# Attention score trees for the shared units: GpSimd keeps three add levels, VectorE does the final sums under a new semaphore

A Trainium2 kernel in raw Bass, reviewed for correctness before it was run.

## The reference

~~~python
import numpy as np
import jax
import jax.numpy as jnp
def _softmax(x, axis=-1):
    return jax.nn.softmax(x, axis=axis)
def _gelu(x):
    return jax.nn.gelu(x, approximate=True)
def _silu(x):
    return jax.nn.silu(x)
def _sigmoid(x):
    return jax.nn.sigmoid(x)
def _layernorm(x, axis=-1, eps=1e-05):
    m = jnp.mean(x, axis=axis, keepdims=True)
    v = jnp.var(x, axis=axis, keepdims=True)
    return (x - m) / jnp.sqrt(v + eps)
def _scatter_add(tgt, idx, src, axis=0):
    return tgt.at[idx].add(src)
def _segment_sum(src, seg, n):
    return jax.ops.segment_sum(src, seg, n)
kernel_name = 'mk_vit_tower_d1_tok_img256_r4_9e0397'
def setup_inputs(seed: int=0):
    np.random.seed(seed)
    _w = jnp.asarray
    def _rec_inputs():
        import jax
        import jax.numpy as jnp
        _rk = jax.random.key(seed)
        x = -0.00040386 + 0.999972 * jax.random.normal(jax.random.fold_in(_rk, 1), (64, 128, 64, 3), jnp.float32)
        return x
    x = _rec_inputs()
    def _L0_tok_setup():
        import jax, jax.numpy as jnp
        import numpy as np
        B, T, J, LAT = (128, 128, 64, 64)
        EPS = 1e-05
        def layernorm(x, g, b):
            m = jnp.mean(x, axis=-1, keepdims=True)
            v = jnp.var(x, axis=-1, keepdims=True)
            return (x - m) * jax.lax.rsqrt(v + EPS) * g + b
        def conv2d(x, w, b, pad):
            y = jax.lax.conv_general_dilated(x, w, window_strides=(1, 1), padding=pad, dimension_numbers=('NCHW', 'OIHW', 'NCHW'))
            return y + b[None, :, None, None]
        key = jax.random.key(seed)
        ks = jax.random.split(key, 10)
        s = 0.02
        return {'x': jax.random.normal(ks[0], (B, T, J, 3), dtype=jnp.float32), 'ln0_g': jnp.ones((J * 3,), jnp.float32), 'ln0_b': jnp.zeros((J * 3,), jnp.float32), 'ln1_g': jnp.ones((J * 2,), jnp.float32), 'ln1_b': jnp.zeros((J * 2,), jnp.float32), 'conv1_w': jax.random.normal(ks[1], (T, T, 5, 3), jnp.float32) * s, 'conv1_b': jnp.zeros((T,), jnp.float32), 'conv2_w': jax.random.normal(ks[2], (T, T, 5, 2), jnp.float32) * s, 'conv2_b': jnp.zeros((T,), jnp.float32), 'conv3_w': jax.random.normal(ks[3], (2 * T, T, 5, 2), jnp.float32) * s, 'conv3_b': jnp.zeros((2 * T,), jnp.float32), 'out_w': jax.random.normal(ks[4], (2 * J, LAT), jnp.float32) * s, 'out_b': jnp.zeros((LAT,), jnp.float32)}
    _L0_tok_all = _L0_tok_setup()
    _L0_tok_in = {k: v for k, v in _L0_tok_all.items() if k in ('ln0_g', 'ln0_b', 'ln1_g', 'ln1_b', 'conv1_w', 'conv1_b', 'conv2_w', 'conv2_b', 'conv3_w', 'conv3_b', 'out_w', 'out_b')}
    del _L0_tok_all
    def _L0_attn_setup():
        import jax, jax.numpy as jnp
        import numpy as np
        D_MODEL = 64
        N_HEAD = 8
        def _l1_scores(q, k):
            scale = 1.0 / np.sqrt(q.shape[-1]).astype(np.float32)
            q_sbhw = q.transpose(1, 0, 2, 3)
            def one_query(qs):
                return -jnp.sum(jnp.abs(qs[:, None, :, :] - k), axis=-1) * scale
            s = jax.lax.map(one_query, q_sbhw)
            return s.transpose(1, 0, 2, 3)
        key = jax.random.key(seed)
        ks = jax.random.split(key, 3)
        b, t = (4, 250)
        x = jax.random.normal(ks[0], (b, t, D_MODEL), jnp.float32)
        wqv_w = 0.005 * jax.random.normal(ks[1], (3 * N_HEAD * D_MODEL, D_MODEL), jnp.float32)
        wqv_b = jnp.zeros((3 * N_HEAD * D_MODEL,), jnp.float32)
        wk = 0.005 * jnp.ones((N_HEAD, D_MODEL), jnp.float32)
        fanin_w = 0.005 * jax.random.normal(ks[2], (D_MODEL, D_MODEL), jnp.float32)
        fanin_b = jnp.zeros((D_MODEL,), jnp.float32)
        return dict(x=x, wqv_w=wqv_w, wqv_b=wqv_b, wk=wk, fanin_w=fanin_w, fanin_b=fanin_b)
    _L0_attn_all = _L0_attn_setup()
    _L0_attn_in = {k: v for k, v in _L0_attn_all.items() if k in ('wqv_w', 'wqv_b', 'wk', 'fanin_w', 'fanin_b')}
    del _L0_attn_all
    def _L0_ffn_setup():
        import jax, jax.numpy as jnp
        import numpy as np
        B, K, D = (128, 16, 64)
        E = 32
        H = int(D * 0.25)
        key = jax.random.key(seed)
        ks = jax.random.split(key, 7)
        d_rs = D ** (-0.5)
        h_rs = H ** (-0.5)
        x = jax.random.normal(ks[0], (B, K, D), dtype=jnp.float32)
        router_w = jax.random.uniform(ks[1], (E, D), jnp.float32, -d_rs, d_rs)
        router_b = jax.random.uniform(ks[2], (E,), jnp.float32, -d_rs, d_rs)
        W1 = jax.random.uniform(ks[3], (E, D, H), jnp.float32, -h_rs, h_rs)
        b1 = jax.random.uniform(ks[4], (E, H), jnp.float32, -h_rs, h_rs)
        W2 = jax.random.uniform(ks[5], (E, H, D), jnp.float32, -d_rs, d_rs)
        b2 = jax.random.uniform(ks[6], (E, D), jnp.float32, -d_rs, d_rs)
        return {'x': x, 'router_w': router_w, 'router_b': router_b, 'W1': W1, 'b1': b1, 'W2': W2, 'b2': b2}
    _L0_ffn_all = _L0_ffn_setup()
    _L0_ffn_in = {k: v for k, v in _L0_ffn_all.items() if k in ('router_w', 'router_b', 'W1', 'b1', 'W2', 'b2')}
    del _L0_ffn_all
    return {'x': x, 'L0_tok_ln0_g': _L0_tok_in['ln0_g'], 'L0_tok_ln0_b': _L0_tok_in['ln0_b'], 'L0_tok_ln1_g': _L0_tok_in['ln1_g'], 'L0_tok_ln1_b': _L0_tok_in['ln1_b'], 'L0_tok_conv1_w': _L0_tok_in['conv1_w'], 'L0_tok_conv1_b': _L0_tok_in['conv1_b'], 'L0_tok_conv2_w': _L0_tok_in['conv2_w'], 'L0_tok_conv2_b': _L0_tok_in['conv2_b'], 'L0_tok_conv3_w': _L0_tok_in['conv3_w'], 'L0_tok_conv3_b': _L0_tok_in['conv3_b'], 'L0_tok_out_w': _L0_tok_in['out_w'], 'L0_tok_out_b': _L0_tok_in['out_b'], 'L0_attn_wqv_w': _L0_attn_in['wqv_w'], 'L0_attn_wqv_b': _L0_attn_in['wqv_b'], 'L0_attn_wk': _L0_attn_in['wk'], 'L0_attn_fanin_w': _L0_attn_in['fanin_w'], 'L0_attn_fanin_b': _L0_attn_in['fanin_b'], 'L0_ffn_router_w': _L0_ffn_in['router_w'], 'L0_ffn_router_b': _L0_ffn_in['router_b'], 'L0_ffn_W1': _L0_ffn_in['W1'], 'L0_ffn_b1': _L0_ffn_in['b1'], 'L0_ffn_W2': _L0_ffn_in['W2'], 'L0_ffn_b2': _L0_ffn_in['b2']}
def reference(x, L0_tok_ln0_g, L0_tok_ln0_b, L0_tok_ln1_g, L0_tok_ln1_b, L0_tok_conv1_w, L0_tok_conv1_b, L0_tok_conv2_w, L0_tok_conv2_b, L0_tok_conv3_w, L0_tok_conv3_b, L0_tok_out_w, L0_tok_out_b, L0_attn_wqv_w, L0_attn_wqv_b, L0_attn_wk, L0_attn_fanin_w, L0_attn_fanin_b, L0_ffn_router_w, L0_ffn_router_b, L0_ffn_W1, L0_ffn_b1, L0_ffn_W2, L0_ffn_b2):
    import jax
    import jax.numpy as jnp
    def _L0_tok_ref(x, ln0_g, ln0_b, ln1_g, ln1_b, conv1_w, conv1_b, conv2_w, conv2_b, conv3_w, conv3_b, out_w, out_b):
        import jax, jax.numpy as jnp
        import numpy as np
        B, T, J, LAT = (128, 128, 64, 64)
        EPS = 1e-05
        def layernorm(x, g, b):
            m = jnp.mean(x, axis=-1, keepdims=True)
            v = jnp.var(x, axis=-1, keepdims=True)
            return (x - m) * jax.lax.rsqrt(v + EPS) * g + b
        def conv2d(x, w, b, pad):
            y = jax.lax.conv_general_dilated(x, w, window_strides=(1, 1), padding=pad, dimension_numbers=('NCHW', 'OIHW', 'NCHW'))
            return y + b[None, :, None, None]
        b, t, j, d = x.shape
        h = layernorm(x.reshape(b, t, j * 3), ln0_g, ln0_b).reshape(b, t, j, 3)
        h = jax.nn.relu(conv2d(h, conv1_w, conv1_b, ((2, 2), (1, 1))))
        h = layernorm(h.reshape(b, t, j * 3), ln0_g, ln0_b).reshape(b, t, j, 3)
        h = jax.nn.relu(conv2d(h, conv2_w, conv2_b, ((2, 2), (0, 0))))
        h = layernorm(h.reshape(b, t, j * 2), ln1_g, ln1_b).reshape(b, t, j, 2)
        h = jax.nn.relu(conv2d(h, conv3_w, conv3_b, ((2, 2), (0, 0))))
        h = h.reshape(b, 2 * t, j)
        res = jnp.concatenate([h[:, :t, :], h[:, t:, :]], axis=2)
        res = layernorm(res, ln1_g, ln1_b)
        return res @ out_w + out_b
    def _L0_attn_ref(x, wqv_w, wqv_b, wk, fanin_w, fanin_b):
        import jax, jax.numpy as jnp
        import numpy as np
        D_MODEL = 64
        N_HEAD = 8
        def _l1_scores(q, k):
            scale = 1.0 / np.sqrt(q.shape[-1]).astype(np.float32)
            q_sbhw = q.transpose(1, 0, 2, 3)
            def one_query(qs):
                return -jnp.sum(jnp.abs(qs[:, None, :, :] - k), axis=-1) * scale
            s = jax.lax.map(one_query, q_sbhw)
            return s.transpose(1, 0, 2, 3)
        b, t, d = x.shape
        h = N_HEAD
        v = (x @ wqv_w.T + wqv_b).reshape(b, t, 3 * h, d)
        q, vf, vb = (v[:, :, :h], v[:, :, h:2 * h], v[:, :, 2 * h:])
        k = x[:, :, None, :] * wk[None, None]
        a = _l1_scores(q, k)
        a = jnp.concatenate([a, jnp.zeros((b, 1, t, h), a.dtype)], axis=1)
        a = jax.nn.softmax(a, axis=1)[:, :t]
        bf = jnp.einsum('bsdh,bshw->bdhw', a, vf)
        bb = jnp.einsum('bdsh,bshw->bdhw', a, vb)
        o = (bf + bb).sum(axis=2).reshape(b, t, d)
        y = o * jax.nn.sigmoid(1.702 * o)
        y = y @ fanin_w.T + fanin_b
        return x + y
    def _L0_ffn_ref(x, router_w, router_b, W1, b1, W2, b2):
        import jax, jax.numpy as jnp
        import numpy as np
        B, K, D = (128, 16, 64)
        E = 32
        H = int(D * 0.25)
        xf = x.reshape(-1, D)
        logits = xf @ router_w.T + router_b
        idx = jnp.argmax(logits, axis=-1)
        w1t = jnp.take(W1, idx, axis=0)
        h = jnp.einsum('nd,ndh->nh', xf, w1t) + jnp.take(b1, idx, axis=0)
        h = jax.nn.relu(h)
        w2t = jnp.take(W2, idx, axis=0)
        out = jnp.einsum('nh,nhd->nd', h, w2t) + jnp.take(b2, idx, axis=0)
        out = jax.nn.relu(out)
        return out.reshape(x.shape)
    h = _L0_tok_ref(x, L0_tok_ln0_g, L0_tok_ln0_b, L0_tok_ln1_g, L0_tok_ln1_b, L0_tok_conv1_w, L0_tok_conv1_b, L0_tok_conv2_w, L0_tok_conv2_b, L0_tok_conv3_w, L0_tok_conv3_b, L0_tok_out_w, L0_tok_out_b)
    h = h + _L0_attn_ref(_layernorm(h, axis=-1), L0_attn_wqv_w, L0_attn_wqv_b, L0_attn_wk, L0_attn_fanin_w, L0_attn_fanin_b)
    h = h + _L0_ffn_ref(_layernorm(h, axis=-1), L0_ffn_router_w, L0_ffn_router_b, L0_ffn_W1, L0_ffn_b1, L0_ffn_W2, L0_ffn_b2)
    return h
_drawn_inputs = setup_inputs
def setup_inputs(seed=0):
    import zlib
    import numpy as np
    out = dict(_drawn_inputs(seed))
    spreads = {'L0_tok_ln0_g': (1.0, 0.2),
     'L0_tok_ln0_b': (0.0, 0.1),
     'L0_tok_ln1_g': (1.0, 0.2),
     'L0_tok_ln1_b': (0.0, 0.1),
     'L0_tok_conv1_b': (0.0, 0.1),
     'L0_tok_conv2_b': (0.0, 0.1),
     'L0_tok_conv3_b': (0.0, 0.1),
     'L0_tok_out_b': (0.0, 0.1),
     'L0_attn_wqv_b': (0.0, 0.685),
     'L0_attn_wk': (0.004999999888241291, 0.6),
     'L0_attn_fanin_b': (0.0, 0.1)}
    factors = {'L0_attn_wqv_w': 8.0, 'L0_attn_fanin_w': 5.469, 'L0_ffn_b1': 4.026}
    for name, (base, spread) in spreads.items():
        noise = np.random.default_rng([zlib.crc32(name.encode()), seed]).standard_normal(out[name].shape)
        drawn = base * np.exp(spread * noise) if base else spread * noise
        out[name] = jnp.asarray(drawn.astype(out[name].dtype))
    for name, factor in factors.items():
        out[name] = (out[name] * factor).astype(out[name].dtype)
    return out
~~~

## The kernel before

This version passed the check below.

Parts that the change does not touch are left out, as marked.

~~~python
from contextlib import ExitStack
import concourse.bass as bass
from concourse import mybir
F32 = mybir.dt.float32
BF16 = mybir.dt.bfloat16
ALU = mybir.AluOpType
ACT = mybir.ActivationFunctionType
AX = mybir.AxisListType
T = 128
J = 64
LAT = 64
HEADS = 8
HW = HEADS * LAT
E, HID = 32, 16
EPS = 1e-5
SB = 16
CHUNKS = T // SB
RING = 4
SLOTS = 2 * CHUNKS * HEADS
NOT_CHOSEN = -1e30
SHARED = [(2, 5), (3, 5), (2, 5), (1, 5), (2, 5), (1, 5), (2, 5), (0, 2, 4, 6),
          (), (1, 5), (2, 5), (1, 5), (2, 5), (1, 4, 5, 6), (2, 5), (0, 2, 4, 6)]
assert len(SHARED) == 2 * CHUNKS and all(len(x) % 2 == 0 and HEADS - 1 not in x for x in SHARED)
A_PAIR = sum(len(x) for x in SHARED)
TREES = A_PAIR // 2
D_PAIR = SLOTS - A_PAIR
PLACES = 3
GROUPS = 3
assert TREES % GROUPS == 0
LEVELS = 6
def shared(slot):
    return slot % HEADS in SHARED[slot // HEADS]
D_BEFORE = [sum(not shared(x) for x in range(s)) for s in range(SLOTS + 1)]
A_BEFORE = [sum(shared(x) for x in range(s)) for s in range(SLOTS + 1)]
class Steps:
    def __init__(self, names):
        self.names = names.split()
    def after(self, n, name):
        return n * len(self.names) + (self.names.index(name) + 1)
TOK_PE = Steps("conv1 conv2 conv3 turn out")
TOK_ACT = Steps("relu1 relu2 relu3a relu3b turned")
LN = "stat{0}0 stat{0}1 wait{0} aggr{0}0 aggr{0}1 eps{0} "
LN_APPLY = "gain{0}0 gain{0}1 shift{0}0 shift{0}1 "
TOK_DVE = Steps("".join(LN.format(x) + LN_APPLY.format(x) for x in "abc") + LN.format("d") + "norm0 norm1 h")
TOK_POOL = Steps("rstda rstdb rstdc rstdd")
NORM_DVE = Steps("stat0 stat1 wait aggr0 aggr1 eps x0 x1")
NORM_POOL = Steps("rstd hx")
NORM_PE = Steps("turn")
NORM_ACT = Steps("turned0 turned")
HAND_ACT = Steps("xT hx")
K_POOL = Steps("k rest1 part3")
K_ACT = Steps("part1 part2 kTa kTb")
K_PE = Steps("kTa kTb")
Q_PE = Steps("q")
Q_ACT = Steps("qpart1 qpart2")
Q_DVE = Steps("qrest1")
Q_POOL = Steps("qpart3")
AT_PE = Steps("vf vb turna turnb pv")
AT_ACT = Steps("vf vb exp0 exp1 exp2 exp3 exp4 exp5 exp6 exp7 scale0 scale1 scale2 scale3 scale4 scale5 scale6 scale7 turneda turnedb half tanh")
AT_DVE = Steps("den rden sum gate")
EX_PE = Steps("fan turn route turnoh hida hidb out back")
EX_DVE = Steps("h2 stat0 stat1 wait aggr0 aggr1 eps x0 x1 max eq rev max2 noh result")
EX_POOL = Steps("rstd")
EX_ACT = Steps("turned0 turned noh oh relua relub relu0 relu")
def spread(slot, at, length, count):
    return [n for n in range(count) if at + n * length // count == slot]
KQ_AT = dict(k=0, part1=11, rest1=12, part2=24, part3=25, kTa=44, kTb=46, q=10, qpart1=11, qrest1=14,
             qpart2=16, qpart3=16)
AT_AT = dict(vf=2, vb=3, exp=8, exp_len=9, den=19, scale=19, scale_len=7, turna=25, turnb=27, pv=30, pv_len=8,
             half=36, sum=37, tanh=43, gate=41)
SECOND = 66
EX_AT = dict(fan=43, h2=42, rstd=47, x=50, turn=52, route=55, pick=56, turnoh=58, hida=60, hidb=63, out=65, back=72)
NORM_AT = dict(stat=19, rstd=20, x=30, turn=42, hx=53)
HAND_AT = dict(xT=31, hx=46)
TOK_AT = dict(a=2, conv1=14, len1=15, b=35, conv2=46, len2=10, c=58, conv3=70, len3=22, d=91, turn=103,
              out=104, root=0, gap=9)
def vit_tower(nc, a, out):
    PAIRS = a["x"].shape[0] // 2
    x_v = a["x"].rearrange("b t f -> t b f")
    out_v = out.rearrange("b t w -> t b w")
    with ExitStack() as ctx:
        def sb(name, shape, dt=F32):
            return ctx.enter_context(nc.sbuf_tensor(name, shape, dt))
        def sem(name):
            return ctx.enter_context(nc.semaphore(name))
# ... lines 86 to 133 left out
        kparts = sb("kparts", [T, HEADS, 2, 3, 32], BF16)
        kT = sb("kT", [T, 2, HEADS, 2, T], BF16)
        qrest = sb("qrest", [T, HW])
        qparts = sb("qparts", [T, 2, 3, HW], BF16)
        flat = sb("flat", [T, RING, SB, HW], BF16)
        absd = sb("absd", [T, GROUPS, 2, 2, SB, 32])
        S = sb("S", [T, 2, HEADS, T])
        P = sb("P", [T, HEADS, 2, T])
        den = sb("den", [T, HEADS])
        den1 = sb("den1", [T, HEADS])
        rden = sb("rden", [T, HEADS])
        v = sb("v", [T, HEADS, 2, LAT])
        o_half = sb("o_half", [T, T])
        o = sb("o", [T, T])
# ... lines 148 to 160 left out
        result = sb("result", [T, 2, LAT])
        psU = ctx.enter_context(nc.psum_tensor("psU", [T, PLACES, 2, SB, 32], F32))
        psC = ctx.enter_context(nc.psum_tensor("psC", [T, 512], F32))
        psZ = ctx.enter_context(nc.psum_tensor("psZ", [T, 512], F32))
        psZb = psZ[:, :].bitcast(BF16)
        loaded_first = sem("loaded_first")
        loaded = sem("loaded")
        ready = sem("ready")
        filled = sem("filled")
        zeroed = sem("zeroed")
        x_in = sem("x_in")
        stored = sem("stored")
        flat_in = [sem(f"flat_in{n}") for n in range(RING)]
        d_made = sem("d_made")
        d_done = sem("d_done")
        a_made = sem("a_made")
        a_abs = sem("a_abs")
        a_tree = sem("a_tree")
        tok_pe, tok_act, tok_dve, tok_pool = (sem("tok_" + e) for e in ("pe", "act", "dve", "pool"))
        norm_pe, norm_act, norm_dve, norm_pool = (sem("norm_" + e) for e in ("pe", "act", "dve", "pool"))
        hand_act = sem("hand_act")
        keys_pe, keys_act, keys_pool = (sem("keys_" + e) for e in ("pe", "act", "pool"))
        queries_pe, queries_act, queries_dve, queries_pool = (sem("queries_" + e) for e in ("pe", "act", "dve", "pool"))
        at_pe, at_act, at_dve = (sem("at_" + e) for e in ("pe", "act", "dve"))
        ex_pe, ex_act, ex_dve, ex_pool = (sem("ex_" + e) for e in ("pe", "act", "dve", "pool"))
        first = [(ident, a["ident"]), (ln0g, a["ln0g"]), (ln0b, a["ln0b"]), (w1, a["w1"]), (b1, a["b1"])]
        weights = [
            (w2, a["w2"]), (b2, a["b2"]), (ln1g, a["ln1g"]), (ln1b, a["ln1b"]), (w3, a["w3"]), (b3, a["b3"]),
            (ln1g_col, a["ln1g_col"]), (ln1b_col, a["ln1b_col"]), (wout, a["wout"]), (bout, a["bout"]),
            (wk, a["wk"]), (rank, a["rank"]), (we2, a["we2"]),
        ]
        parts_of = [
            (wqv[0:65, :], a["wqv"]), (wfan[0:65, :], a["wfan"]), (wroute[0:65, :], a["wroute"]),
            (we1[0:65, :], a["we1"]), (we1[96:128, :], a["shut"]), (be2[0:E, :], a["be2"]),
        ]
        READY = 15
        FIRST = 16 * len(first)
        LOADED = 16 * (len(weights) + len(parts_of))
        block = ctx.enter_context(nc.Block())
        def program(eng, prologue, iteration, epilogue):
            prologue()
            iteration(0, late=False)
            with eng.Fori(1, PAIRS - 2) as i:
                iteration(i)
            iteration(PAIRS - 2, tokens=False)
            iteration(PAIRS - 1, tokens=False, ahead=False)
            epilogue()
        @block.sync
        def _(sp):
            sp.dma_start(xin[:, :, :], x_v[:, 0:2, :]).then_inc(x_in, 16)
            for dst, src in first:
                sp.dma_start(dst[:], src).then_inc(loaded_first, 16)
            for dst, src in weights:
                sp.dma_start(dst[:], src).then_inc(loaded, 16)
            sp.wait_ge(zeroed, 1)
            for dst, src in parts_of:
                sp.dma_start(dst, src).then_inc(loaded, 16)
            def load_x(p):
                sp.wait_ge(tok_dve, TOK_DVE.after(p - 1, "gaina1"))
                sp.dma_start(xin[:, :, :], x_v[:, bass.ds(2 * p, 2), :]).then_inc(x_in, 16)
            def load_flat(batch, b, c):
                for part in range(3):
                    sp.dma_start(flat[96 + part:97 + part, c % RING, :, :],
                                 qparts[SB * c:SB * c + SB, b, part, :]).then_inc(flat_in[c % RING], 16)
            def store(p):
                sp.wait_ge(ex_dve, EX_DVE.after(p, "result"))
                sp.dma_start(out_v[:, bass.ds(2 * p, 2), :], result[:, :, :]).then_inc(stored, 16)
            def prologue():
                load_x(1)
                sp.wait_ge(queries_pool, Q_POOL.after(0, "qpart3"))
                for c in range(RING):
                    load_flat(0, 0, c)
            def iteration(i, late=True, tokens=True, ahead=True):
                if tokens:
                    load_x(i + 2)
                for j in range(2 * CHUNKS):
                    c = j + RING
                    if c < 2 * CHUNKS or ahead:
                        sp.wait_ge(d_made, D_PAIR * i + D_BEFORE[HEADS * (j + 1)])
                        load_flat(2 * i + c // CHUNKS, c // CHUNKS % 2, c % CHUNKS)
                    if j == 10 and late:
                        store(i - 1)
            def epilogue():
                store(PAIRS - 1)
                sp.wait_ge(stored, 16 * PAIRS)
            program(sp, prologue, iteration, epilogue)
        @block.tensor
        def _(pe):
# ... lines 249 to 253 left out
            def unit(i, slot):
# ... lines 255 to 259 left out
                if hd == 0:
                    pe.wait_ge(flat_in[c % RING], 48 * (4 * i + (slot // HEADS) // RING + 1))
                if slot % 64 == 64 - RING * HEADS and not (isinstance(i, int) and 2 * i + b + 1 == 2 * PAIRS):
                    pe.wait_ge(queries_pool, Q_POOL.after(2 * i + b + 1, "qpart3"))
# ... lines 264 to 269 left out
                elif shared(before):
                    pe.wait_ge(a_abs, A_PAIR * j + A_BEFORE[before + 1])
                else:
                    pe.wait_ge(d_done, D_PAIR * j + D_BEFORE[before + 1])
# ... lines 274 to 347 left out
            def attend(p, b, slot):
# ... lines 349 to 356 left out
                for n, name in enumerate(("turna", "turnb")):
                    if slot == AT_AT[name]:
                        take_bank(at_act, AT_ACT.after(g, ("turneda", "turnedb")[n]))
                        pe.wait_ge(at_act, AT_ACT.after(g, ("scale3", "scale7")[n]))
                        for m in range(4):
                            mm = nc.tensor.transpose(psZ[:, m * T:m * T + T], P[:, 4 * n + m, 0, :], ident[:, :])
                        mm.then_inc(at_pe, 1)
                for n in spread(slot, AT_AT["pv"], AT_AT["pv_len"], HEADS):
                    if n == 0:
                        take_bank(at_dve, AT_DVE.after(g, "sum"))
                        pe.wait_ge(at_act, AT_ACT.after(g, "turnedb"))
                    mm = nc.tensor.matmul(psZ[:, 0:2 * T], v[:, n, :, :].rearrange("p a w -> p (a w)"),
                                          P[:, n, :, :].rearrange("p a t -> p (a t)"),
# ... lines 370 to 414 left out
            def prologue():
                pe.wait_ge(loaded_first, FIRST)
                pe.wait_ge(ready, READY)
                for s in range(SLOTS):
                    if s == TOK_AT["conv2"]:
                        pe.wait_ge(loaded, LOADED)
                    tok(0, s)
                for s in range(SLOTS):
                    norm(0, s)
                    kq(0, 0, s - SECOND)
                    tok(1, s)
            def iteration(i, late=True, tokens=True, ahead=True):
                if not isinstance(i, int) or i > 0:
                    if KQ_AT["kTb"] > AT_AT["pv"]:
                        bank[0] = (keys_act, K_ACT.after(2 * i, "kTb"))
                    else:
                        bank[0] = (at_dve, AT_DVE.after(2 * i - 2, "sum"))
                for s in range(SLOTS):
                    unit(i, s)
                    if late:
                        attend(i - 1, 1, s)
                    kq(i, 1, s)
                    if late:
                        experts(i - 1, s)
                    if ahead:
                        norm(i + 1, s)
                    attend(i, 0, s - SECOND)
                    if ahead:
                        kq(i + 1, 0, s - SECOND)
                    if tokens:
                        tok(i + 2, s)
            def epilogue():
                for s in range(SLOTS):
                    attend(PAIRS - 1, 1, s)
                    experts(PAIRS - 1, s)
            program(pe, prologue, iteration, epilogue)
        @block.scalar
        def _(act):
            def unit(i, slot):
                if not shared(slot):
                    return
                n = A_BEFORE[slot]
                act.wait_ge(a_made, A_PAIR * i + n + 1)
                if n % 2 == 0 and not (isinstance(i, int) and i == 0 and n < 2 * GROUPS):
                    act.wait_ge(a_tree, LEVELS * (TREES * i + n // 2 - (GROUPS - 1)))
                nc.scalar.activation(absd[:, n // 2 % GROUPS, n % 2], psU[:, slot % PLACES], ACT.Abs).then_inc(a_abs, 1)
            def tok(p, slot):
                if slot == TOK_AT["conv1"] + TOK_AT["len1"]:
                    act.wait_ge(tok_pe, TOK_PE.after(p, "conv1"))
                    nc.scalar.activation(y1[:, :, :], psC[:, 0:6 * J].rearrange("p (b f) -> p b f", b=2), ACT.Relu,
                                         bias=b1[:, 0:1]).then_inc(tok_act, 1)
                if slot == TOK_AT["conv2"] + TOK_AT["len2"]:
                    act.wait_ge(tok_pe, TOK_PE.after(p, "conv2"))
                    nc.scalar.activation(y2[:, :, :], psC[:, 0:4 * J].rearrange("p (b f) -> p b f", b=2), ACT.Relu,
                                         bias=b2[:, 0:1]).then_inc(tok_act, 1)
                if slot == TOK_AT["conv3"] + TOK_AT["len3"]:
                    act.wait_ge(tok_pe, TOK_PE.after(p, "conv3"))
                    for hf in range(2):
                        nc.scalar.activation(res[:, :, hf * J:hf * J + J],
                                             psC[:, hf * T:hf * T + T].rearrange("p (b j) -> p b j", b=2), ACT.Relu,
                                             bias=b3[:, hf:hf + 1]).then_inc(tok_act, 1)
                if slot == TOK_AT["turn"] + 1:
                    act.wait_ge(tok_pe, TOK_PE.after(p, "turn"))
# ... lines 478 to 480 left out
            def norm(p, slot):
                if slot == NORM_AT["turn"] + 1:
                    act.wait_ge(norm_pe, NORM_PE.after(p, "turn"))
                    if not (isinstance(p, int) and p == 0):
                        act.wait_ge(hand_act, HAND_ACT.after(p - 1, "xT"))
                    for b in range(2):
                        nc.scalar.activation(x1T[0:LAT, b * T:b * T + T], psZ[b * LAT:b * LAT + LAT, 0:T],
                                             ACT.Copy).then_inc(norm_act, 1)
            def hand(p, slot):
                if slot == HAND_AT["xT"]:
                    if not (isinstance(p, int) and p == 0):
                        act.wait_ge(at_pe, AT_PE.after(2 * p - 1, "vb"))
                    act.wait_ge(norm_act, NORM_ACT.after(p, "turned"))
                    nc.scalar.activation(x1T_late[0:LAT, :], x1T[0:LAT, :], ACT.Copy).then_inc(hand_act, 1)
                if slot == HAND_AT["hx"]:
                    if not (isinstance(p, int) and p == 0):
                        act.wait_ge(ex_dve, EX_DVE.after(p - 1, "h2"))
                    act.wait_ge(norm_pool, NORM_POOL.after(p, "hx"))
                    nc.scalar.activation(hx_late[:, :, :], hx[:, :, :], ACT.Copy).then_inc(hand_act, 1)
            def kq(p, b, slot):
# ... lines 501 to 507 left out
                for n, name in enumerate(("kTa", "kTb")):
                    if slot == KQ_AT[name] + 1:
                        act.wait_ge(keys_pe, K_PE.after(g, name))
                        if not (isinstance(p, int) and p == 0):
                            act.wait_ge(d_made, D_PAIR * (p - 1) + D_BEFORE[64 * (b + 1)])
                        nc.scalar.activation(kT[0:96, b, 4 * n:4 * n + 4, :, :].rearrange("p h a t -> p (h a t)"),
                                             psZb[0:96, 0:8 * T], ACT.Copy).then_inc(keys_act, 1)
                if slot == KQ_AT["qpart1"]:
                    act.wait_ge(queries_pe, Q_PE.after(g, "q"))
                    if not (isinstance(p, int) and p == 0):
                        act.wait_ge(flat_in[RING - 1], 48 * (4 * (p - 1) + 2 * b + 2))
                        act.wait_ge(flat_in[RING - 2], 48 * (4 * (p - 1) + 2 * b + 2))
                        act.wait_ge(flat_in[RING - 3], 48 * (4 * (p - 1) + 2 * b + 2))
                        act.wait_ge(flat_in[RING - 4], 48 * (4 * (p - 1) + 2 * b + 2))
                    nc.scalar.activation(qparts[:, b, 0, :], psZ[:, :], ACT.Copy).then_inc(queries_act, 1)
                if slot == KQ_AT["qpart2"]:
                    act.wait_ge(queries_dve, Q_DVE.after(g, "qrest1"))
                    nc.scalar.activation(qparts[:, b, 1, :], qrest[:, :], ACT.Copy).then_inc(queries_act, 1)
            def attend(p, b, slot):
                g = 2 * p + b
                for n, name in enumerate(("vf", "vb")):
                    if slot == AT_AT[name] + 1:
                        act.wait_ge(at_pe, AT_PE.after(g, name))
                        nc.scalar.activation(v[:, :, 1 - n, :], psZ[:, :].rearrange("p (h w) -> p h w", h=HEADS),
                                             ACT.Copy).then_inc(at_act, 1)
                for n in spread(slot, AT_AT["exp"], AT_AT["exp_len"], HEADS):
                    if n == 0:
                        act.wait_ge(d_done, D_PAIR * p + D_BEFORE[64 * (b + 1)])
                        act.wait_ge(a_tree, LEVELS * (TREES * p + A_BEFORE[64 * (b + 1)] // 2))
                    nc.scalar.activation(P[:, n, 0, :], S[:, b, n, :], ACT.Exp, scale=-1.0 / 8.0,
                                         accum_out=den[:, n:n + 1]).then_inc(at_act, 1)
                for n in spread(slot, AT_AT["scale"], AT_AT["scale_len"], HEADS):
                    if n == 0:
                        act.wait_ge(at_dve, AT_DVE.after(g, "rden"))
                    nc.scalar.activation(P[:, n, 0, :], P[:, n, 0, :], ACT.Copy, scale=rden[:, n:n + 1]).then_inc(at_act, 1)
                for n, name in enumerate(("turna", "turnb")):
                    if slot == AT_AT[name] + 1:
                        act.wait_ge(at_pe, AT_PE.after(g, name))
                        nc.scalar.activation(P[:, 4 * n:4 * n + 4, 1, :],
                                             psZ[:, :].rearrange("p (h t) -> p h t", h=4), ACT.Copy).then_inc(at_act, 1)
                if slot == AT_AT["half"]:
                    act.wait_ge(at_pe, AT_PE.after(g, "pv"))
                    if not (isinstance(g, int) and g == 0):
                        act.wait_ge(at_dve, AT_DVE.after(g - 1, "sum"))
                    nc.scalar.activation(o_half[0:LAT, :], psZ[LAT:2 * LAT, T:2 * T], ACT.Copy).then_inc(at_act, 1)
                if slot == AT_AT["tanh"]:
                    act.wait_ge(at_dve, AT_DVE.after(g, "sum"))
                    nc.scalar.activation(th[0:LAT, :], o[0:LAT, :], ACT.Tanh, scale=0.851).then_inc(at_act, 1)
            def experts(p, slot):
                if slot == EX_AT["turn"] + 1:
# ... lines 558 to 576 left out
            def prologue():
                act.wait_ge(loaded_first, FIRST)
                act.wait_ge(ready, READY)
                for s in range(SLOTS):
                    if s == TOK_AT["conv2"]:
                        act.wait_ge(loaded, LOADED)
                    tok(0, s)
                for s in range(SLOTS):
                    norm(0, s)
                    kq(0, 0, s - SECOND)
                    tok(1, s)
            def iteration(i, late=True, tokens=True, ahead=True):
                for s in range(SLOTS):
                    unit(i, s)
                    if late:
                        attend(i - 1, 1, s)
                    kq(i, 1, s)
                    if late:
                        experts(i - 1, s)
                    hand(i, s)
# ... lines 597 to 603 left out
            def epilogue():
                for s in range(SLOTS):
                    attend(PAIRS - 1, 1, s)
                    experts(PAIRS - 1, s)
            program(act, prologue, iteration, epilogue)
        @block.vector
        def _(dve):
            def unit(i, slot):
                if shared(slot):
                    return
                b, c, hd = slot // 64, slot // HEADS % CHUNKS, slot % HEADS
                n = D_BEFORE[slot]
                if slot % 64 == 0 and not (isinstance(i, int) and i == 0):
                    dve.wait_ge(at_act, AT_ACT.after(2 * i + b - 2, "exp7"))
                dve.wait_ge(d_made, D_PAIR * i + n + 1)
                nc.vector.tensor_reduce(S[:, b, hd, SB * c:SB * c + SB],
                                        psU[:, slot % PLACES].rearrange("p a s w -> p s a w"), AX.XY, ALU.add,
                                        apply_absolute_value=True).then_inc(d_done, 1)
            def stats(x, name, sm, after):
                for b in range(2):
                    nc.vector.bn_stats(st[name][:, b, :], x[:, b, :]).then_inc(sm, 1)
                dve.wait_ge(sm, after("stat1"))
                nc.vector.memset(spare[:, :], 0.0).then_inc(sm, 1)
                for b in range(2):
                    nc.vector.bn_aggr(mv[name][:, b, :], st[name][:, b, :]).then_inc(sm, 1)
                dve.wait_ge(sm, after("aggr1"))
                nc.vector.tensor_scalar_add(ve[name][:, :], mv[name][:, :, 1], EPS).then_inc(sm, 1)
            def affine(x, name, g, bb, dst, n, p):
                for b in range(2):
                    nc.vector.scalar_tensor_tensor(lt[:, b, 0:n], x[:, b, :], mv[name][:, b, 0:1], g[:, :],
                                                   ALU.subtract, ALU.mult).then_inc(tok_dve, 1)
                dve.wait_ge(tok_pool, TOK_POOL.after(p, "rstd" + name))
                for b in range(2):
                    dve.wait_ge(tok_dve, TOK_DVE.after(p, f"gain{name}{b}"))
                    nc.vector.scalar_tensor_tensor(dst[:, b, 2:2 + J, :].rearrange("p j w -> p (j w)"),
                                                   lt[:, b, 0:n], rstd[name][:, b:b + 1], bb[:, :],
                                                   ALU.mult, ALU.add).then_inc(tok_dve, 1)
            def tok(p, slot):
                def after(name):
                    return lambda s: TOK_DVE.after(p, s[:-1] + name + s[-1])
                if slot == TOK_AT["a"]:
                    dve.wait_ge(x_in, 16 * (p + 1))
                    if not (isinstance(p, int) and p == 0):
                        dve.wait_ge(tok_dve, TOK_DVE.after(p - 1, "h"))
                    stats(xin, "a", tok_dve, after("a"))
# ... lines 649 to 668 left out
                if slot == TOK_AT["out"] + 1:
# ... lines 670 to 672 left out
                    nc.vector.tensor_tensor(h[:, :, :], psC[:, 0:2 * LAT].rearrange("p (b w) -> p b w", b=2),
                                            bout[:, :, :], ALU.add).then_inc(tok_dve, 1)
            def norm(p, slot):
                if slot == NORM_AT["stat"]:
# ... lines 677 to 693 left out
            def attend(p, b, slot):
                g = 2 * p + b
                if slot == AT_AT["den"]:
                    dve.wait_ge(at_act, AT_ACT.after(g, "exp7"))
                    nc.vector.tensor_scalar_add(den1[:, :], den[:, :], 1.0).then_inc(at_dve, 1)
                    dve.wait_ge(at_dve, AT_DVE.after(g, "den"))
                    nc.vector.reciprocal(rden[:, :], den1[:, :]).then_inc(at_dve, 1)
                if slot == AT_AT["sum"]:
                    dve.wait_ge(at_act, AT_ACT.after(g, "half"))
                    if not (isinstance(g, int) and g == 0):
                        dve.wait_ge(at_dve, AT_DVE.after(g - 1, "gate"))
                    nc.vector.tensor_tensor(o[0:LAT, :], psZ[0:LAT, 0:T], o_half[0:LAT, :], ALU.add)\
                        .then_inc(at_dve, 1)
                if slot == AT_AT["gate"]:
                    dve.wait_ge(at_act, AT_ACT.after(g, "tanh"))
                    nc.vector.scalar_tensor_tensor(gT[0:LAT, b, :], th[0:LAT, :], 1.0, o[0:LAT, :],
                                                   ALU.add, ALU.mult).then_inc(at_dve, 1)
            def experts(p, slot):
                def done(name):
# ... lines 713 to 715 left out
                if slot == EX_AT["h2"]:
                    dve.wait_ge(ex_pe, EX_PE.after(p, "fan"))
                    dve.wait_ge(hand_act, HAND_ACT.after(p, "hx"))
                    nc.vector.scalar_tensor_tensor(h2[:, :, :], zl, 0.5, hx_late[:, :, :],
                                                   ALU.mult, ALU.add).then_inc(ex_dve, 1)
                    dve.wait_ge(ex_dve, done("h2"))
                    stats(h2, "e", ex_dve, done)
# ... lines 723 to 727 left out
                if slot == EX_AT["pick"]:
                    dve.wait_ge(ex_pe, EX_PE.after(p, "route"))
                    nc.vector.tensor_reduce(top[:, :], zr, AX.X, ALU.max).then_inc(ex_dve, 1)
                    dve.wait_ge(ex_dve, done("max"))
                    nc.vector.tensor_tensor(eq[:, :, :], zr, top[:, :].unsqueeze(2).broadcast_to([T, 2, E]),
# ... lines 733 to 735 left out
                    dve.wait_ge(ex_dve, done("rev"))
                    nc.vector.tensor_reduce(top2[:, :], rev[:, :, :], AX.X, ALU.max).then_inc(ex_dve, 1)
                    dve.wait_ge(ex_dve, done("max2"))
                    nc.vector.tensor_tensor(noh[:, :, :], rev[:, :, :], top2[:, :].unsqueeze(2).broadcast_to([T, 2, E]),
                                            ALU.is_lt).then_inc(ex_dve, 1)
                if slot == EX_AT["back"] + 1:
                    dve.wait_ge(ex_pe, EX_PE.after(p, "back"))
                    if not (isinstance(p, int) and p == 0):
                        dve.wait_ge(stored, 16 * p)
                    nc.vector.tensor_tensor(result[:, :, :], zl, h2[:, :, :], ALU.add).then_inc(ex_dve, 1)
            def prologue():
                for t in (c1in, c2in, c3in, xa, ohT):
# ... lines 748 to 761 left out
                def fill(part):
                    rows = slice(32 * part, 32 * part + 32)
                    nc.vector.tensor_copy(
                        flat[rows].rearrange("p r s (n w) -> p (r s n) w", w=32),
                        ident_b[rows, rows].unsqueeze(1).broadcast_to([32, RING * SB * HW // 32, 32])) \
                        .then_inc(filled, 1)
                dve.wait_ge(ready, READY)
                for s in range(SLOTS):
                    tok(0, s)
                    if s == TOK_AT["conv1"]:
                        fill(0)
                        dve.wait_ge(loaded, LOADED)
                    if s == TOK_AT["conv3"]:
                        fill(1)
                for s in range(SLOTS):
                    norm(0, s)
                    kq(0, 0, s - SECOND)
                    tok(1, s)
                    if s == TOK_AT["conv1"]:
                        fill(2)
            def iteration(i, late=True, tokens=True, ahead=True):
                for s in range(SLOTS):
                    unit(i, s)
                    if late:
                        attend(i - 1, 1, s)
                    kq(i, 1, s)
                    if late:
                        experts(i - 1, s)
                    if ahead:
                        norm(i + 1, s)
                    attend(i, 0, s - SECOND)
                    if ahead:
                        kq(i + 1, 0, s - SECOND)
                    if tokens:
                        tok(i + 2, s)
            def epilogue():
                for s in range(SLOTS):
                    attend(PAIRS - 1, 1, s)
                    experts(PAIRS - 1, s)
            program(dve, prologue, iteration, epilogue)
        @block.gpsimd
        def _(pool):
            def unit(i, slot):
                if not shared(slot) or A_BEFORE[slot] % 2 == 0:
                    return
                b, c, hd = slot // 64, slot // HEADS % CHUNKS, slot % HEADS
                n = A_BEFORE[slot]
                heads = SHARED[slot // HEADS]
                first = heads[heads.index(hd) - 1]
                buf = n // 2 % GROUPS
                base = LEVELS * (TREES * i + n // 2)
                pool.wait_ge(a_abs, A_PAIR * i + n + 1)
                t = absd[:, buf]
                lo, hi = (t[:, :, m].rearrange("p u s w -> p u (s w)") for m in range(2))
                nc.gpsimd.tensor_tensor(lo, lo, hi, ALU.add).then_inc(a_tree, 1)
                w = 32
                for level in range(1, LEVELS):
                    w //= 2
                    lo, hi = t[:, :, 0, :, 0:w], t[:, :, 0, :, w:2 * w]
                    dst = lo
                    if level == LEVELS - 1:
                        dst = S[:, b, first:hd + 1:hd - first, SB * c:SB * c + SB].unsqueeze(3)
                        if slot % 64 < 8 and not (isinstance(i, int) and i == 0):
                            pool.wait_ge(at_act, AT_ACT.after(2 * i + b - 2, "exp7"))
                    pool.wait_ge(a_tree, base + level)
                    nc.gpsimd.tensor_tensor(dst, lo, hi, ALU.add).then_inc(a_tree, 1)
            def root(name, dve_sem, value, pool_sem):
                pool.wait_ge(dve_sem, value)
                nc.gpsimd.tensor_tensor(rstd[name][:, :], ve[name][:, :], half[:, :], ALU.pow).then_inc(pool_sem, 1)
            def tok(p, slot):
                for name in "abcd":
                    if slot == TOK_AT[name] + TOK_AT["root"]:
                        root(name, tok_dve, TOK_DVE.after(p, "eps" + name), tok_pool)
            def norm(p, slot):
                if slot == NORM_AT["rstd"]:
                    root("n", norm_dve, NORM_DVE.after(p, "eps"), norm_pool)
                if slot == NORM_AT["hx"]:
                    pool.wait_ge(norm_dve, NORM_DVE.after(p, "x1"))
                    if not (isinstance(p, int) and p == 0):
                        pool.wait_ge(hand_act, HAND_ACT.after(p - 1, "hx"))
                    nc.gpsimd.tensor_tensor(hx[:, :, :], h[:, :, :], x1[:, :, :], ALU.add).then_inc(norm_pool, 1)
            def kq(p, b, slot):
                g = 2 * p + b
                if slot == KQ_AT["k"]:
                    pool.wait_ge(norm_dve, NORM_DVE.after(p, "x1"))
                    if not (isinstance(g, int) and g == 0):
                        pool.wait_ge(keys_pool, K_POOL.after(g - 1, "part3"))
                    nc.gpsimd.tensor_tensor(k[:, :, :, :].rearrange("p h a w -> p h (a w)"),
                                            x1[:, b, :].unsqueeze(1).broadcast_to([T, HEADS, LAT]),
                                            wk[:, :, :], ALU.mult).then_inc(keys_pool, 1)
                if slot == KQ_AT["rest1"]:
                    pool.wait_ge(keys_act, K_ACT.after(g, "part1"))
                    nc.gpsimd.tensor_tensor(k[:, :, :, :], k[:, :, :, :], kparts[:, :, :, 0, :],
                                            ALU.subtract).then_inc(keys_pool, 1)
                if slot == KQ_AT["part3"]:
                    pool.wait_ge(keys_act, K_ACT.after(g, "part2"))
                    nc.gpsimd.tensor_tensor(kparts[:, :, :, 2, :], k[:, :, :, :], kparts[:, :, :, 1, :],
                                            ALU.subtract).then_inc(keys_pool, 1)
                if slot == KQ_AT["qpart3"]:
                    pool.wait_ge(queries_act, Q_ACT.after(g, "qpart2"))
                    nc.gpsimd.tensor_tensor(qparts[:, b, 2, :], qrest[:, :], qparts[:, b, 1, :],
                                            ALU.subtract).then_inc(queries_pool, 1)
            def experts(p, slot):
                if slot == EX_AT["rstd"]:
                    root("e", ex_dve, EX_DVE.after(p, "eps"), ex_pool)
            def prologue():
                pool.wait_ge(ready, READY)
                for s in range(SLOTS):
                    if s == TOK_AT["conv2"]:
                        pool.wait_ge(loaded, LOADED)
                    tok(0, s)
                for s in range(SLOTS):
                    norm(0, s)
                    kq(0, 0, s - SECOND)
                    tok(1, s)
            def iteration(i, late=True, tokens=True, ahead=True):
                for s in range(SLOTS):
                    unit(i, s)
# ... lines 880 to 928 left out
def kernel(**inputs):
# ... lines 930 to 934 left out
    aps = {name: nc.dram_tensor("in_" + name, v.shape, mb.dt.from_np(v.dtype), kind="ExternalInput").ap()
           for name, v in arrays.items()}
    out = nc.dram_tensor("out_h", (arrays["x"].shape[0], T, LAT), F32, kind="ExternalOutput").ap()
# ... lines 938 to 941 left out
~~~

## The change

The pairs of units whose absolute values ScalarE writes to `absd` were folded from 64 values to one by six GpSimd adds. GpSimd now does three adds, down to eight values, and VectorE finishes each pair with one `tensor_reduce` into `S`. That reduce is issued `LAST_AFTER` = 8 slots after the pair's second unit, so VectorE seldom waits for the tree. A new semaphore `a_done` counts finished pairs and replaces `a_tree` where ScalarE reuses a group of `absd` or starts the exponentials.

~~~diff
--- before.py
+++ after.py
@@ -26,9 +26,10 @@
 D_PAIR = SLOTS - A_PAIR
 PLACES = 3
 GROUPS = 3
 assert TREES % GROUPS == 0
-LEVELS = 6
+LEVELS = 3
+LAST_AFTER = 8
 def shared(slot):
     return slot % HEADS in SHARED[slot // HEADS]
 D_BEFORE = [sum(not shared(x) for x in range(s)) for s in range(SLOTS + 1)]
 A_BEFORE = [sum(shared(x) for x in range(s)) for s in range(SLOTS + 1)]
@@ -175,8 +176,9 @@
         d_done = sem("d_done")
         a_made = sem("a_made")
         a_abs = sem("a_abs")
         a_tree = sem("a_tree")
+        a_done = sem("a_done")
         tok_pe, tok_act, tok_dve, tok_pool = (sem("tok_" + e) for e in ("pe", "act", "dve", "pool"))
         norm_pe, norm_act, norm_dve, norm_pool = (sem("norm_" + e) for e in ("pe", "act", "dve", "pool"))
         hand_act = sem("hand_act")
         keys_pe, keys_act, keys_pool = (sem("keys_" + e) for e in ("pe", "act", "pool"))
@@ -455,9 +457,9 @@
                     return
                 n = A_BEFORE[slot]
                 act.wait_ge(a_made, A_PAIR * i + n + 1)
                 if n % 2 == 0 and not (isinstance(i, int) and i == 0 and n < 2 * GROUPS):
-                    act.wait_ge(a_tree, LEVELS * (TREES * i + n // 2 - (GROUPS - 1)))
+                    act.wait_ge(a_done, TREES * i + n // 2 - (GROUPS - 1))
                 nc.scalar.activation(absd[:, n // 2 % GROUPS, n % 2], psU[:, slot % PLACES], ACT.Abs).then_inc(a_abs, 1)
             def tok(p, slot):
                 if slot == TOK_AT["conv1"] + TOK_AT["len1"]:
                     act.wait_ge(tok_pe, TOK_PE.after(p, "conv1"))
@@ -532,9 +534,9 @@
                                              ACT.Copy).then_inc(at_act, 1)
                 for n in spread(slot, AT_AT["exp"], AT_AT["exp_len"], HEADS):
                     if n == 0:
                         act.wait_ge(d_done, D_PAIR * p + D_BEFORE[64 * (b + 1)])
-                        act.wait_ge(a_tree, LEVELS * (TREES * p + A_BEFORE[64 * (b + 1)] // 2))
+                        act.wait_ge(a_done, TREES * p + A_BEFORE[64 * (b + 1)] // 2)
                     nc.scalar.activation(P[:, n, 0, :], S[:, b, n, :], ACT.Exp, scale=-1.0 / 8.0,
                                          accum_out=den[:, n:n + 1]).then_inc(at_act, 1)
                 for n in spread(slot, AT_AT["scale"], AT_AT["scale_len"], HEADS):
                     if n == 0:
@@ -618,8 +620,23 @@
                 dve.wait_ge(d_made, D_PAIR * i + n + 1)
                 nc.vector.tensor_reduce(S[:, b, hd, SB * c:SB * c + SB],
                                         psU[:, slot % PLACES].rearrange("p a s w -> p s a w"), AX.XY, ALU.add,
                                         apply_absolute_value=True).then_inc(d_done, 1)
+            def last_adds(i, slot):
+                if not shared(slot) or A_BEFORE[slot] % 2 == 0:
+                    return
+                b, c, hd = slot // 64, slot // HEADS % CHUNKS, slot % HEADS
+                n = A_BEFORE[slot]
+                heads = SHARED[slot // HEADS]
+                first = heads[heads.index(hd) - 1]
+                dve.wait_ge(a_tree, LEVELS * (TREES * i + n // 2 + 1))
+                nc.vector.tensor_reduce(S[:, b, first:hd + 1:hd - first, SB * c:SB * c + SB],
+                                        absd[:, n // 2 % GROUPS, :, 0, :, 0:8], AX.X, ALU.add).then_inc(a_done, 1)
+            def shared_units(i, slot, late):
+                if slot >= LAST_AFTER:
+                    last_adds(i, slot - LAST_AFTER)
+                elif late:
+                    last_adds(i - 1, slot + SLOTS - LAST_AFTER)
             def stats(x, name, sm, after):
                 for b in range(2):
                     nc.vector.bn_stats(st[name][:, b, :], x[:, b, :]).then_inc(sm, 1)
                 dve.wait_ge(sm, after("stat1"))
@@ -781,8 +798,9 @@
                         fill(2)
             def iteration(i, late=True, tokens=True, ahead=True):
                 for s in range(SLOTS):
                     unit(i, s)
+                    shared_units(i, s, late)
                     if late:
                         attend(i - 1, 1, s)
                     kq(i, 1, s)
                     if late:
@@ -795,20 +813,19 @@
                     if tokens:
                         tok(i + 2, s)
             def epilogue():
                 for s in range(SLOTS):
+                    if s < LAST_AFTER:
+                        last_adds(PAIRS - 1, s + SLOTS - LAST_AFTER)
                     attend(PAIRS - 1, 1, s)
                     experts(PAIRS - 1, s)
             program(dve, prologue, iteration, epilogue)
         @block.gpsimd
         def _(pool):
             def unit(i, slot):
                 if not shared(slot) or A_BEFORE[slot] % 2 == 0:
                     return
-                b, c, hd = slot // 64, slot // HEADS % CHUNKS, slot % HEADS
                 n = A_BEFORE[slot]
-                heads = SHARED[slot // HEADS]
-                first = heads[heads.index(hd) - 1]
                 buf = n // 2 % GROUPS
                 base = LEVELS * (TREES * i + n // 2)
                 pool.wait_ge(a_abs, A_PAIR * i + n + 1)
                 t = absd[:, buf]
@@ -817,15 +834,10 @@
                 w = 32
                 for level in range(1, LEVELS):
                     w //= 2
                     lo, hi = t[:, :, 0, :, 0:w], t[:, :, 0, :, w:2 * w]
-                    dst = lo
-                    if level == LEVELS - 1:
-                        dst = S[:, b, first:hd + 1:hd - first, SB * c:SB * c + SB].unsqueeze(3)
-                        if slot % 64 < 8 and not (isinstance(i, int) and i == 0):
-                            pool.wait_ge(at_act, AT_ACT.after(2 * i + b - 2, "exp7"))
                     pool.wait_ge(a_tree, base + level)
-                    nc.gpsimd.tensor_tensor(dst, lo, hi, ALU.add).then_inc(a_tree, 1)
+                    nc.gpsimd.tensor_tensor(lo, lo, hi, ALU.add).then_inc(a_tree, 1)
             def root(name, dve_sem, value, pool_sem):
                 pool.wait_ge(dve_sem, value)
                 nc.gpsimd.tensor_tensor(rstd[name][:, :], ve[name][:, :], half[:, :], ALU.pow).then_inc(pool_sem, 1)
             def tok(p, slot):
~~~

## The check

The check is the build for the chip, then a run in the instruction-level simulator with its race detector on. The run must end, and the outputs must be finite and agree with the reference within bounds. The ways it can end:

A. it passes
B. a data race: two accesses to the same memory (SBUF, PSUM or DRAM) that nothing orders, a PSUM bank conflict among them
C. a semaphore race: a wait that different increments can meet, or an increment or clear that is not ordered with a wait and can change what the wait sees
D. deadlock or hang: instructions wait on each other for ever, whether the build finds the cycle, the simulator stops, or the run times out
E. NaN or inf turns up in an output or on the way
F. wrong values: finite, but they differ from the reference by more than the check allows
G. a read of memory that was never written or still holds another tile's data, or an access out of bounds
H. the build refuses the kernel: no space, an operand or instruction that the hardware rules do not allow, or a check of the builder such as low-precision accumulation
I. the chip stops the program with an error

## The review, before the run

**Deadlock over the three `absd` groups and the delayed reduce.** This place deserves the least trust. ScalarE's first Abs of tree t now waits for VectorE's reduce of tree t-3, which sits at slot second(t-3)+8. VectorE gets there only after `unit` of that slot, which needs PE. With `PLACES = 3`, PE needs the Abs or reduce of three slots earlier. The wait is safe if first(t) comes after second(t-3)+8-3.

The 18 (first, second) pairs are 2,5; 11,13; 18,21; 25,29; 34,37; 41,45; 50,53; 56,58; 60,62; 73,77; 82,85; 89,93; 98,101; 105,108; 109,110; 114,117; 120,122; 124,126. The tightest cases include:
- t=16: first 120 against reduce slot 116.
- t=15: first 114 against 109.
- t=18, the next pair's tree 0: first 130 against 125.
- t=17: first 124 against 118.
- t=14: first 109 against 101.

Every reduce lies at least four slots before the Abs that needs it.

Some waits run forward in slots. VectorE `gate` at 41 (107 for b=0) waits for ScalarE `tanh` at 43 (109). The Abs at 41 needs tree 2, reduced at 29, and the Abs at 109 needs tree 11, reduced at 101. VectorE `h2` at 42 waits for PE `fan` at 43, which needs nothing newer. VectorE at slot X waits for GpSimd at X-8, whose own waits reach ScalarE and VectorE no later than about X-8. No cycle closes.

**Counts.** GpSimd increments `a_tree` three times per tree: level 0, then `range(1, 3)`. VectorE waits for `LEVELS * (TREES * i + n // 2 + 1)`, exactly the end of that tree. `a_done` rises once per tree. Reuse waits for `TREES * i + n // 2 - (GROUPS - 1)` = t-2, meaning trees 0 to t-3 are finished. With 18 trees per pair, `n // 2 % GROUPS` stays consistent across trips.

**Loop edges.** Trees 16 and 17 (second slots 122 and 126) are reduced at slots 2 and 6 of the next iteration through `last_adds(i - 1, slot + SLOTS - LAST_AFTER)`. Iteration 0 has `late=False` and skips this. The epilogue does it for `PAIRS - 1`. The total is 18·PAIRS, with none lost or doubled.

**Exponentials.** For b=0 the wait needs nine trees; tree 8 is reduced at slot 70 and `exp` starts at 66+8 = 74. For b=1 it needs 18; the last is reduced at slot 6 and `exp` starts at slot 8.

**`S` overwritten while read.** GpSimd's wait on `exp7` is gone together with its writes to `S`. VectorE performs the same wait in `unit` at slots 0 and 64. Neither is shared (`SHARED[0]` is (2,5), `SHARED[8]` is empty), so the early return does not skip it. Reduces for b=0 start at slot 13 and those for b=1 at slot 85, both after the wait in VectorE's order.

**`absd` order.** ScalarE writes, GpSimd waits `a_abs`, VectorE waits `a_tree`, and ScalarE waits `a_done` before rewriting. The second Abs of a tree follows in ScalarE's order. ScalarE's wait on `a_done` carries the same GpSimd progress as the old `a_tree` wait.

**Semaphore order.** Only GpSimd increments `a_tree` and only VectorE increments `a_done`, each in program order. The count pattern for `a_tree` is the old one with 3 in place of 6.

**Shapes and values.** After three levels the partial sums are in `t[:, :, 0, :, 0:8]`, all written. The reduce input is [128, 2, 16, 8]; the output slice gives heads `first` and `hd`, [128, 2, 16], also when the heads are adjacent (5, 6). `u` 0 is the first unit's head and `u` 1 the second's, matching the output order. `AX.X` from three free dimensions to two follows the `top` reduction. All operands are fp32 in SBUF starting at partition 0. Only summation order changes.

**Space.** One more semaphore and no new buffer.

Chances: A 92%, B 2%, C 1%, D 2%, E 0.5%, F 1%, G 0.5%, H 1%, I 0%.

Forecast: A

## The result

The version passed the check. It also gave the right result on a Trainium2 chip.

## An earlier try

An earlier version of this change gave wrong values:

~~~text
output 0 (64, 128, 64): relative error 1.984e-01 (under 2e-2 is asked for); farthest at (46, 117, 33): 1.895235538482666 for -0.14865745604038239
~~~

From that version to this one:

~~~diff
--- before.py
+++ after.py
@@ -624,19 +624,19 @@
             def last_adds(i, slot):
                 if not shared(slot) or A_BEFORE[slot] % 2 == 0:
                     return
                 b, c, hd = slot // 64, slot // HEADS % CHUNKS, slot % HEADS
                 n = A_BEFORE[slot]
                 heads = SHARED[slot // HEADS]
                 first = heads[heads.index(hd) - 1]
                 dve.wait_ge(a_tree, LEVELS * (TREES * i + n // 2 + 1))
                 nc.vector.tensor_reduce(S[:, b, first:hd + 1:hd - first, SB * c:SB * c + SB],
-                                        absd[:, n // 2 % GROUPS, :, 0, :, 0:4], AX.X, ALU.add).then_inc(a_done, 1)
+                                        absd[:, n // 2 % GROUPS, :, 0, :, 0:8], AX.X, ALU.add).then_inc(a_done, 1)
             def shared_units(i, slot, late):
                 if slot >= LAST_AFTER:
                     last_adds(i, slot - LAST_AFTER)
                 elif late:
                     last_adds(i - 1, slot + SLOTS - LAST_AFTER)
             def stats(x, name, sm, after):
                 for b in range(2):
                     nc.vector.bn_stats(st[name][:, b, :], x[:, b, :]).then_inc(sm, 1)
                 dve.wait_ge(sm, after("stat1"))
~~~

## Which parts matter

Each of these was run through the same check:

- the change without its part at lines 536 to 536 (from `act.wait_ge(a_tree, LEVELS * (TREES * p + A_BEFORE[64 * (b + 1)] // 2)`) of the kernel before: failed with a data race ("RaceCondition: Single-core race (core 0) / READ(S) without proper synchronization with prior op WRITE(S) which is DVE instruction #270, but this READ is only synchronized with DVE instructions through #269. / Prior Instruction I-4860 : DVE TensorReduce wait:S[a_tree]>=R[DVE_tmp_4857] out=[dt.float32@S_set+1136:[[2048, 128], [256, 2], [1, 16]]] in=[dt.float32@absd_set+2048:[[6144, 128], [1024, 2], [32, 16], [1, 8]]] op=AluOpType.add axis=AxisListType.X  update:S[a_done]++1")
- the change without its part at lines 807 to 827 (from `b, c, hd = slot // 64, slot // HEADS % CHUNKS, slot % HEADS`) of the kernel before: was refused by the build ("AssertionError: tensor_tensor free size mismatch: AP[0] has 32 elements per partition, AP[1] has 256 elements per partition /   line 912, in _: program(pool, prologue, iteration, epilogue) /   line 204, in program: iteration(0, late=False)")

## Why

**The width handed from GpSimd to VectorE.** A unit leaves 64 absolute values per score in `absd`. Level 0 adds the two halves `m`, leaving 32. `range(1, LEVELS)` with `LEVELS = 3` runs `w` = 16 and `w` = 8, so the partial sums are columns 0 to 7. The reduce reads `absd[:, n // 2 % GROUPS, :, 0, :, 0:8]`, which is all of them. The earlier try read `0:4` and dropped four of the eight partial sums of each score. Its values were finite and wrong, with a relative error of 1.984e-01 against 2e-2. No wait, output shape or semaphore count differs between the two versions, so that slice alone decides.

**Who may read `S`.** `S` for a shared pair is complete only when VectorE's reduce has finished. The exponentials therefore wait with `act.wait_ge(a_done, TREES * p + A_BEFORE[64 * (b + 1)] // 2)`. With the old `a_tree` line left in place, the target for b=1 is 3·18·(p+1). GpSimd meets that by itself, and the check reported a race on `S`.

The address in that report can be worked out. Offset 1136 is 1024 + 16·7, so b=1, head 0, chunk 7. The stride of 256 adds head 2. That is tree 16 of a pair (slots 120 and 122). The read of `absd` at 2048, group 1, agrees with 16 % 3.

Tree 16 is reduced at slot 2 of the next iteration, while ScalarE starts those exponentials at slot 8. ScalarE's group-reuse wait before slot 8 covers only trees up to 15; tree 16 is covered at slot 11. So the new exponential wait is the line that closes this gap.

**GpSimd's old last step.** With the old body and `LEVELS = 3`, `level == LEVELS - 1` is true at level 2. The destination then has 2·16·1 = 32 elements and the operands 2·16·8 = 256. The build refused exactly these two numbers. The shorter loop and the write of `lo` into itself therefore have to go together.

**Reuse of `absd`.** ScalarE's first Abs of tree t waits for `TREES * i + n // 2 - (GROUPS - 1)`, so tree t-3 must be reduced. The tightest case is tree 16: its Abs is at slot 120, and tree 13 is reduced at 108 + 8 = 116.

A much larger `LAST_AFTER` would close a cycle; this was not run. At 16 the reduce of tree 13 would stand at slot 124. VectorE's unit at slot 123 stands before it in code and waits for PE. PE at 123 waits for the Abs of slot 120, taking `before` as the slot minus `PLACES`; its line is left out. That Abs waits for the reduce VectorE has not reached.

**Writes to `S` against older reads.** GpSimd's wait on `exp7` was removed along with its write. VectorE already waits in `unit` at slots 0 and 64, ahead of its reduces at slot 13 and slot 85. The wait stands after `if shared(slot): return`, so it relies on head 0 being absent from `SHARED[0]` and `SHARED[8]`. A list with head 0 there would skip it (not run).

**Totals.** Each tree gives three `a_tree` increments and one `a_done`. The last two trees of a pair are reduced by the `late` branch or by the epilogue.

**Not settled.** No run isolates the group-reuse wait, the `exp7` ordering, the epilogue's reduces or the value 8 of `LAST_AFTER`.

## On a chip

The result states that this version also gave the right result on a Trainium2 chip, so correctness there was shown once. Nothing shown gives its time, or whether moving the last adds to VectorE made the kernel faster.

## The review in hindsight

The review forecast a pass and was right. Three of its steps bear on what the runs show. It counted that "After three levels the partial sums are in `t[:, :, 0, :, 0:8]`, all written", which is the point where the earlier try failed. It checked that b=1 needs 18 trees, "the last is reduced at slot 6 and `exp` starts at slot 8". The run with the old exponential wait raced on `S` for this same b=1. It also followed trees 16 and 17 across the loop edge, and the reported address belongs to tree 16.

The slot list for all 18 pairs turned the deadlock question into a comparison of numbers: 116 against 120 in the tightest case.

The step on the exponentials names the wait and its tree counts, then compares slot numbers, 6 before 8 and 70 before 74; that comparison bears on whether the wait can be met, not on what orders the accesses. Slot order between two engines orders nothing by itself; the `a_done` wait does. The run with that wait left on `a_tree` had the same slots and still raced.

## What to carry to other kernels

When the last step of a reduction moves to another engine, find every wait that meant "the result is ready" or, where the new engine now reads the buffer last, "the buffer may be rewritten", and move it to the new engine's semaphore. A wait left on the earlier engine's count can be met too soon, and the left-out run here raced for that reason. Work out how many partial sums the shortened part leaves and compare that number with the slice the new last step reads: half the width gave finite, wrong values with every wait intact.
